# A change to a kernel

A Trainium2 kernel in Tile for eight cores. Each change is traced through the code before it is run; then its result is given, and at the end why.

## The inputs

From the reference program:

~~~python
kernel_name = 'mk_xattn_seq_d2_seqx_r4_8c29da'
~~~

The reference program's inputs, by name, type and shape, before any split over the cores:

~~~text
x: bfloat16 [2, 512, 320]
ctx_768: bfloat16 [2, 1024, 192]
L0_xattn_w_q: bfloat16 [320, 320]
L0_xattn_w_k: bfloat16 [192, 320]
L0_xattn_w_v: bfloat16 [192, 320]
L0_xattn_w_k_dis: bfloat16 [192, 320]
L0_xattn_w_v_dis: bfloat16 [192, 320]
L0_xattn_w_out: bfloat16 [320, 320]
L0_xattn_b_out: bfloat16 [320]
L1_xattn_Wq: bfloat16 [320, 320]
L1_xattn_Wk: bfloat16 [192, 320]
L1_xattn_Wv: bfloat16 [192, 320]
L1_xattn_Wo: bfloat16 [320, 320]
L1_xattn_bo: bfloat16 [320]
~~~

## The kernel

This version passes the check below.

~~~python
import contextlib
import concourse.bass as bass
from concourse import mybir
from concourse.kernels.custom_comms.operand import get_peer_info
from concourse.libnrt import PhysicalAddress, logical_to_physical_core_id
BF = mybir.dt.bfloat16
F32 = mybir.dt.float32
ALU = mybir.AluOpType
ACT = mybir.ActivationFunctionType
ET = mybir.EngineType
PS = bass.MemoryType.PSUM
EC = [(0, 112), (112, 112), (224, 96)]
SHIFT = 32.0
def input_shard_spec():
    return {
        "x": ("core_a", ("core_b", "hbm"), None),
        "ctx_768": ("core_a", None, None),
    }
def kernel(tc, ins, outs):
    nc = tc.nc
    out = outs[0]
    x, ctx = ins["x"], ins["ctx_768"]
    ctx0 = ctx[0, :, :]
    with (
        tc.tile_pool(name="const", bufs=1) as cp,
        tc.tile_pool(name="work", bufs=1) as wp,
        tc.tile_pool(name="pt", bufs=14) as ptp,
        tc.manual_schedule(),
        contextlib.ExitStack() as stack,
        contextlib.ExitStack() as kv_done,
    ):
        x_sb = cp.tile([128, 320], BF, name="x_sb")
        tok = cp.tile([128, 192], BF, name="tok")
        wq0 = cp.tile([112, 3, 320], BF, name="wq0")
        wkd = cp.tile([96, 2, 320], BF, name="wkd")
        wk0 = cp.tile([96, 2, 320], BF, name="wk0")
        wvd = cp.tile([96, 2, 320], BF, name="wvd")
        wv0 = cp.tile([96, 2, 320], BF, name="wv0")
        wout = cp.tile([80, 4, 320], BF, name="wout")
        ctx_sb = cp.tile([128, 2, 192], BF, name="ctx_sb")
        wk1 = cp.tile([96, 2, 384], BF, name="wk1")
        wq1 = cp.tile([112, 3, 384], BF, name="wq1")
        wv1 = cp.tile([96, 2, 320], BF, name="wv1")
        wo = cp.tile([128, 3, 320], BF, name="wo")
        b0 = cp.tile([128, 320], BF, name="b0")
        sel0 = cp.tile([128, 128], BF, name="sel0")
        k_sl = [cp.tile([128, 3, 256], BF, name=f"k{d}") for d in range(4)]
        v_sl = [cp.tile([128, 2, 20, 17], BF, name=f"v{d}") for d in range(4)]
        every = cp.tile([128, 8, 320], BF, name="every")
        kbd = cp.tile([80, 4, 2, 48], BF, name="kbd")
        vbd = cp.tile([80, 4, 2, 48], BF, name="vbd")
        def rows(eng, t, w):
            eng.dma_start(out=t[:, 0:2, 0:320], in_=w[0:224, :].rearrange("(c p) e -> p c e", p=112))
            eng.dma_start(out=t[0:96, 2, 0:320], in_=w[224:320, :])
        def dcs(eng, t, w):
            eng.dma_start(out=t[:, :, 0:320], in_=w[:, :].rearrange("(c p) e -> p c e", p=96))
        zero = cp.tile([128, 512], BF, name="zero")
        ones = cp.tile([128, 128], BF, name="ones")
        ot = cp.tile([128, 3, 128], BF, name="ot")
        ident = cp.tile([128, 128], BF, name="ident")
        nc.vector.memset(zero[:], 0.0)
        nc.vector.memset(tok[64:128, :], 0.0)
        nc.vector.memset(tok[32:64, :], 0.0)
        nc.vector.memset(b0[:], 0.0)
        nc.scalar.preload_act_table_set("natural_log_exp_and_others")
        quarter = nc.scalar.partition_id() % 4
        nc.sync.dma_start(out=x_sb[:], in_=x[0, :, :])
        nc.gpsimd.dma_start(out=tok[0:32, :], in_=ctx0[0:32, :])
        nc.gpsimd.dma_start(out=tok[32:48, :], in_=ctx0[1008:1024, :])
        nc.gpsimd.memset(ident[:], 1.0)
        nc.gpsimd.affine_select(out=ident[:], in_=ident[:], compare_op=ALU.is_equal, fill=0.0, base=0,
                                pattern=[[-1, 128]], channel_multiplier=1)
        rows(nc.sync, wq0, ins["L0_xattn_w_q"])
        dcs(nc.sync, wkd, ins["L0_xattn_w_k_dis"])
        dcs(nc.sync, wk0, ins["L0_xattn_w_k"])
        dcs(nc.sync, wvd, ins["L0_xattn_w_v_dis"])
        dcs(nc.sync, wv0, ins["L0_xattn_w_v"])
        nc.sync.dma_start(out=wout[:], in_=ins["L0_xattn_w_out"][:, :].rearrange("(c p) e -> p c e", p=80))
        nc.scalar.dma_start(out=ctx_sb[:], in_=ctx0[bass.ds(quarter * 256, 256), :].rearrange("(p b) c -> p b c", b=2))
        nc.sync.dma_start(out=b0[0:1, :], in_=ins["L0_xattn_b_out"][:].unsqueeze(0))
        nc.sync.dma_start(out=b0[1:2, :], in_=ins["L1_xattn_bo"][:].unsqueeze(0))
        dcs(nc.sync, wk1, ins["L1_xattn_Wk"])
        dcs(nc.sync, wv1, ins["L1_xattn_Wv"])
        rows(nc.sync, wq1, ins["L1_xattn_Wq"])
        mq = cp.tile([128, 8], F32, name="mq")
        nc.gpsimd.memset(mq[:], 1.0)
        nc.gpsimd.affine_select(out=mq[:], in_=mq[:], compare_op=ALU.is_ge, fill=0.0, base=0,
                                pattern=[[-16, 8]], channel_multiplier=1)
        nc.gpsimd.affine_select(out=mq[:], in_=mq[:], compare_op=ALU.is_ge, fill=0.0, base=15,
                                pattern=[[16, 8]], channel_multiplier=-1)
        mqw = cp.tile([128, 8, 128], BF, name="mqw")
        mpar = cp.tile([80, 2], F32, name="mpar")
        nc.gpsimd.memset(mpar[:], 1.0)
        nc.gpsimd.affine_select(out=mpar[:, 1:2], in_=mpar[:, 1:2], compare_op=ALU.is_ge, fill=0.0, base=-40,
                                pattern=[[0, 1]], channel_multiplier=1)
        nc.gpsimd.affine_select(out=mpar[:, 0:1], in_=mpar[:, 0:1], compare_op=ALU.is_ge, fill=0.0, base=39,
                                pattern=[[0, 1]], channel_multiplier=-1)
        b16 = cp.tile([96, 6], BF, name="b16")
        nc.gpsimd.memset(b16[:], 2.0)
        nc.gpsimd.memset(b16[:, 2:3], 1.0)
        nc.gpsimd.memset(b16[:, 5:6], 1.0)
        nc.gpsimd.affine_select(out=b16[:], in_=b16[:], compare_op=ALU.is_ge, fill=0.0, base=0,
                                pattern=[[-16, 6]], channel_multiplier=1)
        nc.gpsimd.affine_select(out=b16[:], in_=b16[:], compare_op=ALU.is_ge, fill=0.0, base=15,
                                pattern=[[16, 6]], channel_multiplier=-1)
        nc.vector.memset(vbd[:, 2:4, :, :], 0.0)
        nc.vector.memset(ot[64:128, 0, :], 0.0)
        nc.vector.memset(wo[64:128, 0, :], 0.0)
        nc.vector.memset(ones[:], 1.0)
        nc.vector.memset(sel0[:], 0.0)
        nc.vector.memset(sel0[0:1, :], 1.0)
        nc.vector.memset(wk1[:, :, 320:384], 0.0)
        nc.vector.memset(wq1[:, :, 320:384], 0.0)
        nc.vector.memset(v_sl[0][:, :, :, 16:17], 1.0)
        def open_exchange():
            nonlocal kv
            nc.gpsimd.memset(every[:].rearrange("p r e -> p (r e)").bitcast(F32), 0.0)
            kv = kv_done.enter_context(tc.collective(
                replica_groups=[list(range(8))], sems=7,
                shared_outs=[t[:] for d in (1, 2, 3) for t in (k_sl[d], v_sl[d])] + [every[:]]))
            w1o = ins["L1_xattn_Wo"]
            nc.gpsimd.dma_start(out=wo[0:64, 0, :], in_=w1o[0:64, :])
            nc.gpsimd.dma_start(out=wo[:, 1:3, :], in_=w1o[64:320, :].rearrange("(c p) e -> p c e", p=128))
        kv = None
        turn = 0
        xt = wp.tile([112, 3, 128], BF, name="xt")
        tokT = wp.tile([96, 2, 3, 16], BF, name="tokT")
        qt = wp.tile([80, 4, 128], BF, name="qt")
        e0t = wp.tile([96, 4, 128], BF, name="e0t")
        r0 = wp.tile([128, 4, 6], BF, name="r0")
        r16 = wp.tile([128, 4, 6, 16], BF, name="r16")
        p0 = wp.tile([96, 4, 128], BF, name="p0")
        vw = wp.tile([96, 4, 320], BF, name="vw")
        ctxT = wp.tile([96, 2, 256], BF, name="ctxT")
        x1t = wp.tile([112, 3, 128], BF, name="x1t")
        qbd = wp.tile([128, 5, 4, 128], BF, name="qbd")
        def q1_mm(ps, m):
            for j, (e0, n) in enumerate(EC):
                nc.tensor.matmul(ps, lhsT=wq1[0:n, j, m * 128:(m + 1) * 128], rhs=x1t[0:n, j, :],
                                 start=j == 0, stop=j == 2)
        psX = stack.enter_context(tc.tile_pool(name="psX", bufs=2, space=PS))
        def mbank(shape, dt=F32):
            return psX.tile(shape, dt, name="m", tag="m")
        with tc.tile_pool(name="psF", bufs=3, space=PS) as psF, tc.tile_pool(name="psG", bufs=3, space=PS) as psG:
            def bank(shape, dt=F32):
                nonlocal turn
                turn += 1
                return (psF if turn % 2 else psG).tile(shape, dt, name="f", tag="f")
            def fbank(shape, dt=F32):
                return psF.tile(shape, dt, name="f", tag="f")
            def gbank(shape, dt=F32):
                return psG.tile(shape, dt, name="f", tag="f")
            junk = mbank([128, 512])
            def warm(n, cols=512):
                for _ in range(n):
                    nc.tensor.matmul(junk[:, 0:cols], lhsT=zero[:, 0:128], rhs=zero[:, 0:cols], start=True, stop=True)
            warm(4)
            for j, (e0, n) in enumerate(EC):
                xps = bank([112, 128], BF)
                nc.tensor.transpose(xps[0:n, :], x_sb[:, e0:e0 + n], ident[:])
                (nc.vector.tensor_copy if j == 1 else nc.scalar.copy)(xt[0:n, j, :], xps[0:n, :])
            nc.scalar.copy(mqw[:], mq[:].unsqueeze(2).broadcast_to([128, 8, 128]))
            open_exchange()
            warm(2, 128)
            qps = [bank([80, 2, 128]) for _ in range(2)]
            def q0_mm(j, ms):
                n = EC[j][1]
                for m in ms:
                    nc.tensor.matmul(qps[m // 2][:, m % 2, :], lhsT=wq0[0:n, j, m * 80:(m + 1) * 80], rhs=xt[0:n, j, :],
                                     start=j == 0 and m % 2 == 0, stop=j == 2 and m % 2 == 1, skip_group_check=True)
            q0_mm(0, range(4))
            q0_mm(1, range(4))
            tps = bank([96, 2, 128], BF)
            for c in range(2):
                nc.tensor.transpose(tps[:, c, :], tok[:, c * 96:(c + 1) * 96], ident[:])
            nc.vector.tensor_copy(tokT[:], tps[:, :, 0:48].rearrange("p c (s t) -> p c s t", t=16))
            q0_mm(2, range(4))
            nc.scalar.copy(qt[:, 0:2, :], qps[0][:])
            nc.vector.tensor_copy(qt[:, 2:4, :], qps[1][:])
            del qps
            def tok_proj(wdis, wan, ms):
                ps = bank([80, 2, 3, 16])
                for w, ts in ((wdis, slice(0, 3, 2)), (wan, slice(1, 2))):
                    for i, m in enumerate(ms):
                        for c in range(2):
                            nc.tensor.matmul(ps[:, i, ts, :], lhsT=w[:, c, m * 80:(m + 1) * 80],
                                             rhs=tokT[:, c, ts, :], start=c == 0, stop=c == 1)
                return ps
            def spread(eng, bd, hf, ps):
                ms = slice(2 * hf, 2 * hf + 2)
                ps = ps[:].rearrange("p m s t -> p m (s t)")
                if eng is nc.scalar:
                    nc.scalar.copy(bd[0:40, ms, 0, :], ps[0:40])
                    nc.scalar.mul(bd[:, ms, 1, :], ps, mpar[:, 1:2])
                else:
                    eng.tensor_tensor(bd[:, ms, :, :], ps.unsqueeze(2).broadcast_to([80, 2, 2, 48]),
                                      mpar[:].unsqueeze(1).unsqueeze(3).broadcast_to([80, 2, 2, 48]), op=ALU.mult)
            spread(nc.vector, kbd, 0, tok_proj(wkd, wk0, (0, 1)))
            spread(nc.vector, kbd, 1, tok_proj(wkd, wk0, (2, 3)))
            def s0_half(hf):
                s = bank([96, 2, 128])
                for i in range(2):
                    m = 2 * hf + i
                    nc.tensor.matmul(s[:, i, :], lhsT=kbd[:, m, :, :], rhs=qt[:, m, :], start=True, stop=True)
                nc.scalar.activation(e0t[:, 2 * hf:2 * hf + 2, :], s[:], ACT.Exp, scale=float(40 ** -0.5))
            s0_half(0)
            spread(nc.vector, vbd, 0, tok_proj(wvd, wv0, (0, 1)))
            s0_half(1)
            vps = tok_proj(wvd, wv0, (2, 3))
            cps = mbank([96, 2, 2, 128], BF)
            def k1_chunks(ms, bank=bank):
                ps = bank([128, len(ms), 256])
                for i, m in enumerate(ms):
                    for c in range(2):
                        nc.tensor.matmul(ps[:, i, :], lhsT=wk1[:, c, m * 128:(m + 1) * 128], rhs=ctxT[:, c, :],
                                         start=c == 0, stop=c == 1)
                return lambda: (nc.vector.tensor_copy if 2 in ms else nc.scalar.copy)(k_sl[0][:, ms[0]:ms[0] + len(ms), :], ps[:])
            def vw_block(m):
                ps = gbank([96, 320])
                nc.tensor.matmul(ps[:], lhsT=vbd[:, m, :, :], rhs=wout[:, m, :], start=True, stop=True)
                nc.scalar.copy(vw[:, m, :], ps[:])
            def l_half(hf):
                l = bank([128, 2, 6])
                for i in range(2):
                    nc.tensor.matmul(l[:, i, :], lhsT=e0t[:, 2 * hf + i, :], rhs=b16[:], start=True, stop=True)
                with nc.allow_low_precision("bf16 softmax normaliser"):
                    nc.vector.reciprocal(r0[:, 2 * hf:2 * hf + 2, :], l[:])
                nc.vector.tensor_copy(r16[:, 2 * hf:2 * hf + 2, :, :],
                                      r0[:, 2 * hf:2 * hf + 2, :].unsqueeze(3).broadcast_to([128, 2, 6, 16]))
            def x1_mm(lhs, rhs, first=False, last=False):
                for j, (e0, n) in enumerate(EC):
                    nc.tensor.matmul(x1ps[j][0:n, :], lhsT=lhs(e0, n), rhs=rhs, start=first, stop=last)
            def rb_half(hf, bank=gbank):
                rb = bank([96, 2, 128])
                for i in range(2):
                    nc.tensor.matmul(rb[:, i, :], lhsT=r16[:, 2 * hf + i, :, :], rhs=ident[:], start=True, stop=True)
                nc.vector.tensor_tensor(p0[:, 2 * hf:2 * hf + 2, :], e0t[:, 2 * hf:2 * hf + 2, :], rb[:], op=ALU.mult)
            l_half(0)
            for c in range(2):
                for b in range(2):
                    nc.tensor.transpose(cps[:, c, b, :], ctx_sb[:, b, c * 96:(c + 1) * 96], ident[:])
            spread(nc.scalar, vbd, 1, vps)
            vw_block(0)
            l_half(1)
            vw_block(1)
            x1ps = [fbank([112, 128]) for _ in range(3)]
            x1_mm(lambda e0, n: x_sb[:, e0:e0 + n], ident[:], first=True)
            x1_mm(lambda e0, n: b0[:, e0:e0 + n], sel0[:])
            rb_half(0)
            vw_block(2)
            rb_half(1, mbank)
            vw_block(3)
            nc.vector.tensor_copy(ctxT[:], cps[:].rearrange("p c b k -> p c (b k)"))
            for m in range(4):
                x1_mm(lambda e0, n: vw[:, m, e0:e0 + n], p0[:, m, :], last=m == 3)
            for j, (e0, n) in enumerate(EC):
                (nc.scalar.copy if j == 1 else nc.vector.tensor_copy)(x1t[0:n, j, :], x1ps[j][0:n, :])
            k1_chunks((0,), gbank)()
            q1 = [mbank([128, 128]), gbank([128, 128]), mbank([128, 2, 128])]
            q1_mm(q1[0][:], 0)
            q1_mm(q1[1][:], 0)
            nc.scalar.mul(qbd[:, 0, 3, :], q1[1][:], mq[:, 3:4])
            k1_chunks((1,), gbank)()
            for m in (1, 2):
                q1_mm(q1[2][:, m - 1, :], m)
            nc.vector.tensor_tensor(qbd[:, 0, 0:3, :], q1[0][:].unsqueeze(1).broadcast_to([128, 3, 128]),
                                    mq[:, 0:3].unsqueeze(2).broadcast_to([128, 3, 128]), op=ALU.mult)
            q1s = wp.tile([128, 3, 128], BF, name="q1s")
            nc.vector.tensor_copy(q1s[:, 0, :], q1[0][:])
            nc.vector.tensor_copy(q1s[:, 1:3, :], q1[2][:])
            def spread_q(g):
                hh = g % 2 * 4
                nc.vector.tensor_tensor(qbd[:, g, :, :], q1s[:, g // 2, :].unsqueeze(1).broadcast_to([128, 4, 128]),
                                        mqw[:, hh:hh + 4, :], op=ALU.mult)
        def pa_of(arm, r):
            root = arm.logical - arm.logical % 8
            return PhysicalAddress.from_phys(
                logical_to_physical_core_id(root + r, arm.node_id_4, trn_type="TRN2"), node_id=arm.node_id_4)
        def send(cc, arm, r, dst, src, sem):
            peer = get_peer_info(arm.pa, pa_of(arm, r))
            cc.remote_dma(dst, src, remote_sem=sem, pid=peer.peer_pid, routing_id=peer.peer_routing_id,
                          dma_engine_mask=peer.peer_dma_mask)
        def arrivals(arm, src, dst):
            return bin(get_peer_info(pa_of(arm, src), pa_of(arm, dst)).peer_dma_mask).count("1")
        with tc.tile_pool(name="psS", bufs=2, space=PS, reuse_waits="tile") as psS:
            x1h = wp.tile([128, 320], BF, name="x1h")
            x1l = wp.tile([128, 320], BF, name="x1l")
            def v1_block(b):
                ps = mbank([128, 320])
                for c in range(2):
                    nc.tensor.matmul(ps[:], lhsT=ctxT[:, c, b * 128:(b + 1) * 128], rhs=wv1[:, c, :],
                                     start=c == 0, stop=c == 1)
                nc.vector.tensor_copy(v_sl[0][:, b, :, 0:16], ps[:].rearrange("p (h d) -> p h d", d=16))
            def exchange():
                inc = set()
                for arm in tc.SwitchCoreId([ET.Pool], n=128):
                    rank = arm.logical % 8
                    for i, sl in enumerate((k_sl, v_sl)):
                        for d in (1, 2, 3):
                            to = rank // 4 * 4 + (rank + d) % 4
                            send(kv, arm, to, sl[d][:], sl[0][:], kv.sems[3 * i + d - 1])
                            inc.add(arrivals(arm, rank, to))
                (inc,) = inc
                for i, sl in enumerate((k_sl, v_sl)):
                    for d in (1, 2, 3):
                        kv.wait_inc(kv.sems[3 * i + d - 1], inc, acquire=[sl[d][:]])
            res = None
            def residual(part):
                nonlocal res
                if part == 0:
                    res = mbank([128, 320])
                    nc.tensor.matmul(res[:], lhsT=ident[:], rhs=x_sb[:], start=True, stop=False)
                    nc.tensor.matmul(res[:], lhsT=ones[:], rhs=b0[:], start=False, stop=False)
                for m in (0,) if part == 0 else (1, 2, 3):
                    nc.tensor.matmul(res[:], lhsT=p0[:, m, :], rhs=vw[:, m, :], start=False, stop=m == 3)
                if part == 1:
                    nc.vector.tensor_copy(x1h[:], res[:])
                    nc.vector.tensor_tensor(x1l[:], res[:], x1h[:], op=ALU.subtract)
                    res = None
            side = [
                [lambda: spread_q(1), lambda: spread_q(2)],
                [lambda: spread_q(3), lambda: k1_chunks((2,), mbank)(), lambda: spread_q(4)],
                [lambda: v1_block(0)],
                [lambda: v1_block(1), exchange],
                [lambda: residual(0)],
                [lambda: residual(1)],
            ]
            units = ([(g, d, b) for d in (0, 1) for g in range(5) for b in range(2)] +
                     [(g, d, b) for g in range(5) for d in (2, 3) for b in range(2)])
            o_bf = wp.tile([128, 20, 16], BF, name="o_bf")
            rl = wp.tile([128, 20], F32, name="rl")
            och = [(0, 64), (64, 128), (192, 128)]
            o = None
            post = []
            def flip(ch):
                c0, n = och[ch]
                t = mbank([128, 128], BF)
                nc.tensor.transpose(t[0:n, :], o_bf[:].rearrange("p h d -> p (h d)")[:, c0:c0 + n], ident[:])
                nc.vector.tensor_copy(ot[0:n, ch, :], t[0:n, :])
            def finish_group(g):
                hs = slice(4 * g, 4 * g + 4)
                nc.vector.reciprocal(rl[:, hs], o[:, hs, 16])
                nc.vector.tensor_tensor(o_bf[:, hs, :], o[:, hs, 0:16],
                                        rl[:, hs].unsqueeze(2).broadcast_to([128, 4, 16]), op=ALU.mult)
                if g in (0, 2):
                    post.append(g // 2)
            def pv(limit):
                nonlocal o
                for _ in range(min(limit, len(pend))):
                    if o is None:
                        o = mbank([128, 20, 17])
                    g, d, b, p = pend.pop(0)
                    for j in range(4):
                        nc.tensor.matmul(o[:, 4 * g + j, :], lhsT=p[:, j, :], rhs=v_sl[d][:, b, 4 * g + j, :],
                                         start=(g, d, b, j) == (0, 0, 0, 0), stop=(d, b, j) == (3, 1, 3),
                                         skip_group_check=True)
                    if (d, b) == (3, 1):
                        finish_group(g)
                        break
            sizes = [2, 2] + [3] * 11 + [2, 1]
            pend, late = [], []
            pos = 0
            for t, n in enumerate(sizes):
                us = units[pos:pos + n]
                pos += n
                s = psS.tile([128, 3, 4, 128], F32, name="s", tag="s")
                for i, (g, d, b) in enumerate(us):
                    nc.tensor.matmul(s[:, i, :, :], lhsT=k_sl[d][:, g // 2, b * 128:(b + 1) * 128],
                                     rhs=qbd[:, g, :, :], start=True, stop=True)
                p = ptp.tile([128, 3, 4, 128], BF, name="p")
                nc.scalar.activation(p[:, 0:n, :, :], s[:, 0:n, :, :], ACT.Exp, scale=0.25, bias=-SHIFT)
                while post:
                    flip(post.pop(0))
                for f in side[t] if t < len(side) else ():
                    f()
                if t > 2:
                    pv(6)
                pend.extend(late)
                late = [(g, d, b, p[:, i, :, :]) for i, (g, d, b) in enumerate(us)]
            fin = [mbank([128, 160]), psS.tile([128, 3, 512], F32, name="fin", tag="s")]
            fin_out = [fin[0][:], fin[1][:, 0, 0:160]]
            def fin_mm(i, lhs, w, first=False, last=False):
                nc.tensor.matmul(fin_out[i], lhsT=lhs, rhs=w[:, 160 * i:160 * i + 160], start=first, stop=last)
            def fin_begin(i):
                fin_mm(i, ident[:], x1h, first=True)
                fin_mm(i, ident[:], x1l)
                for ch in range(2):
                    fin_mm(i, ot[:, ch, :], wo[:, ch, :])
            pv(6)
            fin_begin(0)
            pend.extend(late)
            pv(6)
            fin_begin(1)
            while pend:
                pv(6)
            nc.tensor.matmul(fin[1][:, 1, 0:128], lhsT=o_bf[:, 12:20, :], rhs=ident[:], start=True, stop=True)
            nc.vector.tensor_copy(ot[:, 2, :], fin[1][:, 1, 0:128])
            for i in range(2):
                fin_mm(i, ot[:, 2, :], wo[:, 2, :], last=True)
            mine = wp.tile([128, 320], BF, name="mine")
            nc.vector.tensor_copy(mine[:, 0:160], fin_out[0])
            nc.scalar.copy(mine[:, 160:320], fin_out[1])
        out_v = out.rearrange("b (r p) e -> p (b r) e", p=128)
        for arm in tc.SwitchCoreId([ET.Pool], n=128):
            rank = arm.logical % 8
            if rank == 0:
                kv.wait_inc(kv.sems[6], sum(arrivals(arm, r, 0) for r in range(1, 8)), acquire=[every[:]])
            else:
                send(kv, arm, 0, every[:, rank, :], mine[:], kv.sems[6])
        kv_done.close()
        nc.sync.dma_start(out=out_v[:, 0, :], in_=mine[:])
        nc.scalar.dma_start(out=out_v[:, 1:8, :], in_=every[:, 1:8, :])
~~~

## The check

Each version is built for the chip and then run in the instruction-level simulator with its race detector on. The run must end, and the outputs must be finite and agree with the reference within bounds. A version can fail by a data race, a semaphore race, a deadlock, NaN or inf, wrong values, a read of memory that it has not written, or a refusal by the build. The simulator fills memory that was never written with NaN and refuses most reads of bytes that still belong to an earlier tile. Tile gives a tile its slot at its first write; tiles of one tag take their slots in the order in which the code first writes them, while other ready work may be reordered; a deadlock over slots is found when the kernel is built. The race detector takes semaphore waits and drains, with what follows from them, as order. Queue order serves between TensorE's matmuls and transposes, except in the row-tile case below; on another engine it does not order a compute instruction's write after an earlier compute instruction's read, whatever the distance. It also counts as data races, when nothing orders them, two engines on one PSUM bank and 32-partition quadrant, reads included; two matmuls from different row tiles of one tiling mode into one bank and quadrant; and two Pool instructions in which different Q7 cores both read or both write the same 16 partitions, the cores being counted from each operand's start partition. A wait on an engine's compute instruction covers its earlier compute instructions. Most reads of SBUF or PSUM bytes last written under another tensor's name are refused, padding included.

## Change 1, to the kernel above

~~~diff
--- before.py
+++ after.py
@@ -122,7 +122,6 @@
             nc.gpsimd.dma_start(out=wo[0:64, 0, :], in_=w1o[0:64, :])
             nc.gpsimd.dma_start(out=wo[:, 1:3, :], in_=w1o[64:320, :].rearrange("(c p) e -> p c e", p=128))
         kv = None
-        turn = 0
         xt = wp.tile([112, 3, 128], BF, name="xt")
         tokT = wp.tile([96, 2, 3, 16], BF, name="tokT")
         qt = wp.tile([80, 4, 128], BF, name="qt")
@@ -141,15 +140,11 @@
         psX = stack.enter_context(tc.tile_pool(name="psX", bufs=2, space=PS))
         def mbank(shape, dt=F32):
             return psX.tile(shape, dt, name="m", tag="m")
-        with tc.tile_pool(name="psF", bufs=3, space=PS) as psF, tc.tile_pool(name="psG", bufs=3, space=PS) as psG:
-            def bank(shape, dt=F32):
-                nonlocal turn
-                turn += 1
-                return (psF if turn % 2 else psG).tile(shape, dt, name="f", tag="f")
+        with tc.tile_pool(name="psF", bufs=2, space=PS) as psF, tc.tile_pool(name="psG", bufs=4, space=PS) as psG:
             def fbank(shape, dt=F32):
                 return psF.tile(shape, dt, name="f", tag="f")
-            def gbank(shape, dt=F32):
-                return psG.tile(shape, dt, name="f", tag="f")
+            def bank(shape, dt=F32):
+                return psG.tile(shape, dt, name="g", tag="g")
             junk = mbank([128, 512])
             def warm(n, cols=512):
                 for _ in range(n):
@@ -162,7 +157,7 @@
             nc.scalar.copy(mqw[:], mq[:].unsqueeze(2).broadcast_to([128, 8, 128]))
             open_exchange()
             warm(2, 128)
-            qps = [bank([80, 2, 128]) for _ in range(2)]
+            qps = [fbank([80, 2, 128]) for _ in range(2)]
             def q0_mm(j, ms):
                 n = EC[j][1]
                 for m in ms:
@@ -198,7 +193,7 @@
             spread(nc.vector, kbd, 0, tok_proj(wkd, wk0, (0, 1)))
             spread(nc.vector, kbd, 1, tok_proj(wkd, wk0, (2, 3)))
             def s0_half(hf):
-                s = bank([96, 2, 128])
+                s = fbank([96, 2, 128])
                 for i in range(2):
                     m = 2 * hf + i
                     nc.tensor.matmul(s[:, i, :], lhsT=kbd[:, m, :, :], rhs=qt[:, m, :], start=True, stop=True)
@@ -216,7 +211,7 @@
                                          start=c == 0, stop=c == 1)
                 return lambda: (nc.vector.tensor_copy if 2 in ms else nc.scalar.copy)(k_sl[0][:, ms[0]:ms[0] + len(ms), :], ps[:])
             def vw_block(m):
-                ps = gbank([96, 320])
+                ps = bank([96, 320])
                 nc.tensor.matmul(ps[:], lhsT=vbd[:, m, :, :], rhs=wout[:, m, :], start=True, stop=True)
                 nc.scalar.copy(vw[:, m, :], ps[:])
             def l_half(hf):
@@ -228,9 +223,11 @@
                 nc.vector.tensor_copy(r16[:, 2 * hf:2 * hf + 2, :, :],
                                       r0[:, 2 * hf:2 * hf + 2, :].unsqueeze(3).broadcast_to([128, 2, 6, 16]))
             def x1_mm(lhs, rhs, first=False, last=False):
-                for j, (e0, n) in enumerate(EC):
-                    nc.tensor.matmul(x1ps[j][0:n, :], lhsT=lhs(e0, n), rhs=rhs, start=first, stop=last)
-            def rb_half(hf, bank=gbank):
+                for j in (0, 2, 1):
+                    e0, n = EC[j]
+                    nc.tensor.matmul(x1ps[1][:] if j == 1 else x1ps[0][0:n, j // 2, :], lhsT=lhs(e0, n), rhs=rhs,
+                                     start=first and j != 2, stop=last and j != 0, skip_group_check=True)
+            def rb_half(hf, bank=bank):
                 rb = bank([96, 2, 128])
                 for i in range(2):
                     nc.tensor.matmul(rb[:, i, :], lhsT=r16[:, 2 * hf + i, :, :], rhs=ident[:], start=True, stop=True)
@@ -243,7 +240,7 @@
             vw_block(0)
             l_half(1)
             vw_block(1)
-            x1ps = [fbank([112, 128]) for _ in range(3)]
+            x1ps = [fbank([112, 2, 128]), fbank([112, 128])]
             x1_mm(lambda e0, n: x_sb[:, e0:e0 + n], ident[:], first=True)
             x1_mm(lambda e0, n: b0[:, e0:e0 + n], sel0[:])
             rb_half(0)
@@ -253,25 +250,28 @@
             nc.vector.tensor_copy(ctxT[:], cps[:].rearrange("p c b k -> p c (b k)"))
             for m in range(4):
                 x1_mm(lambda e0, n: vw[:, m, e0:e0 + n], p0[:, m, :], last=m == 3)
-            for j, (e0, n) in enumerate(EC):
-                (nc.scalar.copy if j == 1 else nc.vector.tensor_copy)(x1t[0:n, j, :], x1ps[j][0:n, :])
-            k1_chunks((0,), gbank)()
-            q1 = [mbank([128, 128]), gbank([128, 128]), mbank([128, 2, 128])]
+            nc.vector.tensor_copy(x1t[:, 0, :], x1ps[0][:, 0, :])
+            nc.scalar.copy(x1t[:, 1, :], x1ps[1][:])
+            nc.vector.tensor_copy(x1t[0:96, 2, :], x1ps[0][0:96, 1, :])
+            k1_chunks((0,), bank)()
+            q1 = [mbank([128, 128]), bank([128, 128]), mbank([128, 2, 128])]
             q1_mm(q1[0][:], 0)
             q1_mm(q1[1][:], 0)
             nc.scalar.mul(qbd[:, 0, 3, :], q1[1][:], mq[:, 3:4])
-            k1_chunks((1,), gbank)()
+            k1_chunks((1,), bank)()
             for m in (1, 2):
                 q1_mm(q1[2][:, m - 1, :], m)
             nc.vector.tensor_tensor(qbd[:, 0, 0:3, :], q1[0][:].unsqueeze(1).broadcast_to([128, 3, 128]),
                                     mq[:, 0:3].unsqueeze(2).broadcast_to([128, 3, 128]), op=ALU.mult)
-            q1s = wp.tile([128, 3, 128], BF, name="q1s")
-            nc.vector.tensor_copy(q1s[:, 0, :], q1[0][:])
-            nc.vector.tensor_copy(q1s[:, 1:3, :], q1[2][:])
             def spread_q(g):
                 hh = g % 2 * 4
                 nc.vector.tensor_tensor(qbd[:, g, :, :], q1s[:, g // 2, :].unsqueeze(1).broadcast_to([128, 4, 128]),
                                         mqw[:, hh:hh + 4, :], op=ALU.mult)
+            q1s = wp.tile([128, 3, 128], BF, name="q1s")
+            nc.vector.tensor_copy(q1s[:, 0, :], q1[0][:])
+            spread_q(1)
+            nc.vector.tensor_copy(q1s[:, 1:3, :], q1[2][:])
+            spread_q(2)
         def pa_of(arm, r):
             root = arm.logical - arm.logical % 8
             return PhysicalAddress.from_phys(
@@ -309,22 +309,18 @@
                 nonlocal res
                 if part == 0:
                     res = mbank([128, 320])
-                    nc.tensor.matmul(res[:], lhsT=ident[:], rhs=x_sb[:], start=True, stop=False)
-                    nc.tensor.matmul(res[:], lhsT=ones[:], rhs=b0[:], start=False, stop=False)
-                for m in (0,) if part == 0 else (1, 2, 3):
-                    nc.tensor.matmul(res[:], lhsT=p0[:, m, :], rhs=vw[:, m, :], start=False, stop=m == 3)
-                if part == 1:
+                lhs, rhs = ([(ident[:], x_sb[:]), (ones[:], b0[:])] + [(p0[:, m, :], vw[:, m, :]) for m in range(4)])[part]
+                nc.tensor.matmul(res[:], lhsT=lhs, rhs=rhs, start=part == 0, stop=part == 5)
+                if part == 5:
                     nc.vector.tensor_copy(x1h[:], res[:])
                     nc.vector.tensor_tensor(x1l[:], res[:], x1h[:], op=ALU.subtract)
                     res = None
             side = [
-                [lambda: spread_q(1), lambda: spread_q(2)],
-                [lambda: spread_q(3), lambda: k1_chunks((2,), mbank)(), lambda: spread_q(4)],
+                [lambda: spread_q(3)],
+                [lambda: k1_chunks((2,), mbank)(), lambda: spread_q(4)],
                 [lambda: v1_block(0)],
                 [lambda: v1_block(1), exchange],
-                [lambda: residual(0)],
-                [lambda: residual(1)],
-            ]
+            ] + [[lambda part=part: residual(part)] for part in range(6)]
             units = ([(g, d, b) for d in (0, 1) for g in range(5) for b in range(2)] +
                      [(g, d, b) for g in range(5) for d in (2, 3) for b in range(2)])
             o_bf = wp.tile([128, 20, 16], BF, name="o_bf")
@@ -371,10 +367,10 @@
                 nc.scalar.activation(p[:, 0:n, :, :], s[:, 0:n, :, :], ACT.Exp, scale=0.25, bias=-SHIFT)
                 while post:
                     flip(post.pop(0))
+                if t > 3:
+                    pv(3 if t < 10 else 6)
                 for f in side[t] if t < len(side) else ():
                     f()
-                if t > 2:
-                    pv(6)
                 pend.extend(late)
                 late = [(g, d, b, p[:, i, :, :]) for i, (g, d, b) in enumerate(us)]
             fin = [mbank([128, 160]), psS.tile([128, 3, 512], F32, name="fin", tag="s")]
~~~

### Trace

1. The hunks in order.
- `turn` goes.
- The eight PSUM banks are re-split: psF has 2 slots (tag f, `fbank`), psG has 4 (tag g, `bank`), and psX keeps 2 (tag m).
- `qps` and the `s` of `s0_half` move to psF; `vw_block` moves to `bank`.
- `x1_mm` runs j in order 0, 2, 1, with j=0 and j=2 sharing `x1ps[0]` ([112,2,128]) and j=1 in `x1ps[1]`; start and stop flags change.
- The copies to `x1t` are written out.
- `spread_q(1)` and `spread_q(2)` move to before psS opens, around the two `q1s` copies.
- `residual` becomes six parts, at t=4..9.
- `pv` moves ahead of the side work, starts at t=4, and has limit 3 until t=10.

2. Space and names. 2+4+2 = 8 banks, then psS takes 2x3 with psX 2, again 8. `[112,2,128]` fp32 is 1024 bytes, inside one bank. `bank` is defined before `k1_chunks` and `rb_half` bind it as a default. `spread_q` names `q1s` in its body only, and its first call follows the assignment. No growth in SBUF.

3. Does psF deadlock with two slots? First writes run: `qps[0]`, `qps[1]`, s(0), s(1), `x1ps[0]`, `x1ps[1]`. s(0) needs `qps[0]` released, whose last reader is `nc.scalar.copy(qt[:, 0:2, :], qps[0][:])`, placed earlier. s(1) needs the vector copy of `qps[1]`, also earlier. Each s ends with its own Exp inside `s0_half`, before `x1ps`. `x1ps[0]` is first written at j=0 and `x1ps[1]` at j=1, matching slot order. No tile waits on a later line.

4. Does psG deadlock with four? Order: three `xps`, `tps`, kbd 0, kbd 1, vbd 0, `vps`, l(0), vw 0, l(1), vw 1, rb(0), vw 2, vw 3, k1(0), `q1[1]`, k1(1). The only long holder in the middle is `vps`, read by `spread(nc.scalar, vbd, 1, vps)` after l(0) is written: two live. `q1[1]` is read by the scalar mul before k1(1). At most two or three are live.

5. Do j=0 and j=2 in one bank spoil each other's sums? With first=True, j=0 has `start=first and j != 2` = True and M=112, so four quadrants. The Trainium skill's page on PSUM says such a start clears the bits of the whole bank over the quadrants written. Then j=2 has start False, on columns 128:256 and partitions 0:96; its bits are clear, so it overwrites and sets them. The b0 call and the four vw calls have no start and add. No second start hits that bank, and j=1's start is in the other bank. The columns are disjoint. The sums are right.

6. Flags and reads at the end. At m=3, j=0 has stop False, j=2 and j=1 True; stop has no effect on the data by the same page, and `skip_group_check=True` covers the shared group. Vector reads `x1ps[0][:, 0, :]` (112 rows written by j=0) and `x1ps[0][0:96, 1, :]` (96 rows written by j=2). Scalar reads only `x1ps[1]`. No unwritten row is read, and no bank has two readers on different engines. `q1_mm` reads `x1t[0:96, 2, :]`, exactly what is written. All operands start at partition 0, so no different row tiles meet.

7. Moved `spread_q`. `spread_q(1)` reads `q1s[:, 0, :]` after its copy; `spread_q(2)` reads `q1s[:, 1, :]` after the second copy. `mqw` is written by scalar much earlier; Tile tracks that dependence. The score units: t=0 uses g=0, t=1 uses g=1, t=2 uses g=2,2,3, and t=3 uses g=3,4,4. `spread_q(3)` stands at t=0, and `spread_q(4)` and k1 chunk 2 at t=1. Each comes before its first reader.

8. psX order: junk, cps, rb(1), `q1[0]`, `q1[2]`, k1(2), v1(0), v1(1), then at t=4 `o` (pv now comes first) and `res`. rb(1) takes junk's slot; cps ends at the `ctxT` copy, before q1 needs its slot. At t=4 both v1 tiles have been copied, so `o` and `res` fit. Now `res` is held through t=9: can a `flip` need a third slot before that?

9. Count. At t=4, pend holds the units of t=0..2, 2+2+3 = 7; three are popped and three arrive, so 7 again each trip. Trips t=4..9 pop 18 units (0..17). Group 0 ends with unit 23 (units 20..23 are g=0, d=2,3). At t=10 the limit is 6: units 18..23 are popped and `finish_group(0)` appends to `post`. The flip is at t=11, while part 5 copied `res` out at t=9. The slot is free; the suspicion closes on `pv(3 if t < 10 else 6)`.

10. The rest of the count. t=11 pops 24..27 (g=1 finished), t=12 pops 28..30, and t=13 pops 31 (g=2, post). At t=14 `flip(1)` runs, then 32..35 (g=3). After the loop, pend is 36, 37, 38; `pv(6)` takes them. `fin_begin(0)` uses `ot` chunks 0 and 1, both flipped, and `fin[0]` takes the psX slot the flips left beside `o`. Then 39 finishes group 4. All 40 units are used once, each before the chunk-2 matmul.

11. `p` tiles: 14 slots for 15 trips; the fifteenth needs p(0), whose units 0 and 1 are popped at t=4. Values: pv at t=4 reads `v_sl[0]`, written at t=2 and t=3. d=1 units begin at 10: scores at t=4, after `exchange` at t=3 with its `acquire`. The first matmul into `o` is still (0,0,0,0) with start.

12. `residual`: part 0 starts; 1 adds b0; 2..5 add m=0..3; stop is at part 5, then x1h and x1l are taken. `part=part` binds each value. `side` has 4+6 = 10 entries, all with t < 15. x1l has one PSUM input. x1h is read only in `fin_begin`.

13. psS over the old pools: slot 0 covers psF's two banks and part of psG if laid out in order. The old tiles there end with the `x1ps` copies, k1 copies and the scalar mul, all earlier in the program; `reuse_waits="tile"` leaves the waits to Tile. None of those readers depends on a score, so no cycle forms. Semaphore counts and collective sends are untouched.

14. Weighing: no fault was found. The riskiest new access is the j=2 matmul sharing j=0's bank without a start of its own, closed by `start=first and j != 2` with j=0 issued first over four quadrants; next is the long-held `res`, closed by the limit of 3 up to t=9. The forecast is a pass.

Verdict before the run: it passes the check (chance of passing: 87 in 100).

### Result

The version passed the check.

## Why change 1 passed

A near version read memory that it had not written, or went out of bounds:

~~~text
concourse.bass_interp.WorkerFailure: Worker process crashed during simulation: 1 (exit code 1), 2 (exit code 1), 3 (exit code 1), 4 (exit code 1), 5 (exit code 1), 6 (exit code 1), 7 (exit code 1)
Worker 1 raised RuntimeError: Attempt to read data for sbuf tensor ot_133 (id: 34) accessed memory that's uninitialized
(The other workers' errors are in this exception's `raised`, and on stderr.)
~~~

From that version to this one:

~~~diff
--- before.py
+++ after.py
@@ -369,5 +369,5 @@
                     flip(post.pop(0))
                 if t > 3:
-                    pv(3)
+                    pv(3 if t < 10 else 6)
                 for f in side[t] if t < len(side) else ():
                     f()
~~~

The place most easily broken is the transpose that fills chunk 1 of `ot`. `flip` is called only inside the trip loop, at `while post: flip(post.pop(0))`, before that trip's `pv`. So group 2 must finish by t=13. Its last unit is 31, and `pv` breaks after each group's last unit.

With `pv(3 if t < 10 else 6)`, t=4..9 pop units 0..17, t=10 pops 18..23, t=11 pops 24..27, t=12 pops 28..30, and t=13 pops 31. `post` then holds 1, and t=14 runs `flip(1)`.

With `pv(3)` throughout, t=11 ends at unit 23, t=12 pops 24..26, t=13 pops 27 and breaks, and t=14 pops 28..30. Unit 31 is popped by the `pv(6)` after the loop, where no `flip` follows. `fin_begin(0)` then reads `ot[:, 1, :]`, which nothing has written. That fits the message about `ot_133`; it names the tensor, not the chunk. The deciding order comes from the code, and the rule that an unwritten read is refused from the check.

The shared `x1ps[0]` bank is sound as well: one start over four quadrants, then matmuls without a start, the two groups on disjoint columns, as the Trainium skill's PSUM page allows.

On a chip. No chip run of this version is shown, and a pass in the simulator leaves that open.

The trace in hindsight. Step 10 decided it: its count puts unit 31 at t=13 and `flip(1)` at t=14, so both early chunks of `ot` exist.

Step 9 is false in "the suspicion closes on `pv(3 if t < 10 else 6)`", and step 14 repeats it as "closed by the limit of 3 up to t=9". A trip can pop only units scored at least two trips before, so unit 23, scored at t=8, is first available at t=10, and a flip cannot come before t=11 under any limit.

Step 12 is false in "x1h is read only in `fin_begin`": the `x1l` subtract reads it too.

Step 13 guesses the bank layout ("if laid out in order"). The pass settles for the simulator the slot doubts and the shared bank.

To carry over. When a change lowers or delays a per-trip drain limit, count the units through every trip, early breaks included, and check that each follow-up step run only inside the loop still gets a trip after its trigger.
